# A change to a kernel

A Trainium2 kernel in raw Bass. Each change is traced through the code before it is run; then its result is given, and at the end why.

## The inputs

From the reference program:

~~~python
kernel_name = 'mk_gnn_preln_d1_gnn_r8_3a1a56'
_drawn_inputs = setup_inputs
def setup_inputs(seed: int=0):
    np.random.seed(seed)
    _w = jnp.asarray
    def _rec_inputs():
        import jax
        import jax.numpy as jnp
        _gk = jax.random.key(seed)
        x = -0.0009044 + 1 * jax.random.normal(jax.random.fold_in(_gk, 1), (12500, 32), jnp.float32)
        src = jax.random.randint(jax.random.fold_in(_gk, 2), (400000,), 0, 12500, jnp.int32)
        dst = jax.random.randint(jax.random.fold_in(_gk, 3), (400000,), 0, 12500, jnp.int32)
        _o = jnp.argsort(dst, stable=True)
        src = src[_o]
        dst = dst[_o]
        edge_attr_32 = 0.000196303 + 1.00016 * jax.random.normal(jax.random.fold_in(_gk, 11), (400000, 32), jnp.float32)
        return (x, src, dst, edge_attr_32)
    x, src, dst, edge_attr_32 = _rec_inputs()
    def _L0_gnn_setup():
        import jax, jax.numpy as jnp
        import numpy as np
        N_NODES = 6250
        N_EDGES = 100000
        X_DIM = 32
        E_DIM = 32
        HID = 64
        OUT = 32
        key = jax.random.key(seed)
        ks = jax.random.split(key, 6)
        x = jax.random.normal(ks[0], (N_NODES, X_DIM), dtype=jnp.float32)
        edge_index = jax.random.randint(ks[1], (2, N_EDGES), 0, N_NODES, dtype=jnp.int64)
        edge_attr = jax.random.normal(ks[2], (N_EDGES, E_DIM), dtype=jnp.float32)
        in_dim = 2 * X_DIM + E_DIM
        W1 = jax.random.normal(ks[3], (in_dim, HID), dtype=jnp.float32) * (1.0 / np.sqrt(in_dim))
        b1 = jnp.zeros((HID,), dtype=jnp.float32)
        W2 = jax.random.normal(ks[4], (HID, OUT), dtype=jnp.float32) * (1.0 / np.sqrt(HID))
        b2 = jnp.zeros((OUT,), dtype=jnp.float32)
        return {'x': x, 'edge_index': edge_index, 'edge_attr': edge_attr, 'W1': W1, 'b1': b1, 'W2': W2, 'b2': b2}
    _L0_gnn_all = _L0_gnn_setup()
    _L0_gnn_in = {k: v for k, v in _L0_gnn_all.items() if k in ('W1', 'b1', 'W2', 'b2')}
    del _L0_gnn_all
    return {'x': x, 'src': src, 'dst': dst, 'edge_attr_32': edge_attr_32, 'L0_gnn_W1': _L0_gnn_in['W1'], 'L0_gnn_b1': _L0_gnn_in['b1'], 'L0_gnn_W2': _L0_gnn_in['W2'], 'L0_gnn_b2': _L0_gnn_in['b2']}
def setup_inputs(seed=0):
    import zlib
    import numpy as np
    out = dict(_drawn_inputs(seed))
    spreads = {'L0_gnn_b1': (0.0, 0.1), 'L0_gnn_b2': (0.0, 0.1)}
    factors = {}
    for name, (base, spread) in spreads.items():
        noise = np.random.default_rng([zlib.crc32(name.encode()), seed]).standard_normal(out[name].shape)
        drawn = base * np.exp(spread * noise) if base else spread * noise
        out[name] = jnp.asarray(drawn.astype(out[name].dtype))
    for name, factor in factors.items():
        out[name] = (out[name] * factor).astype(out[name].dtype)
    return out
~~~

## The kernel

This version passes the check below. Parts that the changes do not touch are left out, as marked.

~~~python
from contextlib import ExitStack
import concourse.bass as bass
from concourse import mybir
F32, BF16, I16, I32, U32 = mybir.dt.float32, mybir.dt.bfloat16, mybir.dt.int16, mybir.dt.int32, mybir.dt.uint32
ALU = mybir.AluOpType
ACT = mybir.ActivationFunctionType
AX_X = mybir.AxisListType.X
N, E, F, HID = 12500, 400000, 32, 64
EPS = 1e-5
P = 128
A = 4
LANES = P // A
R = 16
BLK = LANES * R
assert LANES == F == 32
G = -(-E // (A * BLK))
while (E - G * BLK) % (A - 1):
    G += 1
LEN = G * BLK
S = (E - LEN) // (A - 1)
assert 0 < S <= LEN and (A - 1) * S + LEN == E
PN, NJ = 125, 100
assert PN * NJ == N
EP = E // PN
SEARCH = 640
BLOCKS = E // SEARCH
assert BLOCKS * SEARCH == E
HB = 5
NHB = NJ // HB
SLOTS = 4
PAIRS = (G - 1) // 2
assert G % 2 == 1 and PAIRS % 2 == 0
PICKS = 2
PARTS = 3
FOLD = 4
TILES = -(-N // (FOLD * P))
CT = 5
CHUNKS = TILES // CT
FOLD_BITS = FOLD.bit_length() - 1
assert CHUNKS * CT == TILES and N % FOLD == 0 and FOLD == 1 << FOLD_BITS and FOLD * F == P
RING = 2
assert PICKS * CHUNKS % RING == 0
PLACES = ((0, 2, 1), (0, 1, 1), (0, 2, 1), (0, 1, 1))
assert sum(map(sum, PLACES)) == PICKS * CHUNKS and PICKS == 2 and sum(map(sum, PLACES[:2])) == CHUNKS
PAD = 2 * SLOTS * BLK
ZCOL = 1000
ZDMAS = E * F // (P * ZCOL)
CLEARS_IN_FLIGHT, CLEARED_EARLY = 3, 4
assert ZDMAS * P * ZCOL == E * F
D = 16
def wait(eng, sem, v):
    if not isinstance(v, int) or v > 0:
        eng.wait_ge(sem, v)
def over_pairs(eng, first_group, pair):
    first_group()
    for half in range(2):
        pair(half, half, 1)
    with eng.Fori(0, PAIRS // 2 - 1) as i:
        for half in range(2):
            pair(i * 2 + (half + 2), half, i + 2)
def over_groups(eng, step):
    def pair(j, half, turn):
        for m in range(2):
            step(j * 2 + (m + 1), half * 2 + m, turn)
    over_pairs(eng, lambda: step(0, SLOTS - 1, 0), pair)
def before(g, slot, turn):
    return g - 1, (slot - 1) % SLOTS, turn - (slot == 0)
LAST = (G - 1, SLOTS - 1, PAIRS // 2)
def is_first(turn):
    return isinstance(turn, int) and turn == 0
def gathers_by(slot, turn):
    full = slot == SLOTS - 1
    if isinstance(turn, int) and turn <= 1:
        return (turn + full) * (R * D)
    return turn * ((R - PICKS) * D) + (PICKS * D + full * R * D)
def chunk_at(slot, place, m):
    return sum(map(sum, PLACES[:slot])) + sum(PLACES[slot][:place]) + m
def build(nc, x, src, dst, edge_attr, W1, b1, W2, b2, out):
    ctx = ExitStack()
    with ctx:
        def sb(name, shape, dt=F32):
            return ctx.enter_context(nc.sbuf_tensor(name, shape, dt))
        def bank(name):
            return ctx.enter_context(nc.psum_tensor(name, [P, 512], F32))
        def sem(name):
            return ctx.enter_context(nc.semaphore(name))
        src_pad = nc.dram_tensor("src_pad", [E + PAD], I32, kind="Internal").ap()
        h_dram = nc.dram_tensor("h_dram", [N, F], F32, kind="Internal").ap()
        dst_dram = nc.dram_tensor("dst_dram", [BLOCKS, SEARCH], I16, kind="Internal").ap()
        same_dram = nc.dram_tensor("same_dram", [E], BF16, kind="Internal").ap()
        first_rows = nc.dram_tensor("first_rows", [E + N, F], F32, kind="Internal").ap()
        run_max = nc.dram_tensor("run_max", [A * LEN + 1, F], F32, kind="Internal").ap()
        x_sb = sb("x_sb", [PN, NJ, F])
        h_sb = sb("h_sb", [PN, NJ, F])
        work_all = sb("work", [P, 2 * NJ * F])
        work = work_all[0:PN, :]
        table_f = work_all[:, NJ * F:NJ * F + TILES * P].rearrange("p (t f) -> p t f", f=P)
        centred = work[:, 0:NJ * F].rearrange("p (j f) -> p j f", f=F)
        squared = work[:, NJ * F:2 * NJ * F].rearrange("p (j f) -> p j f", f=F)
        out_sb = work[:, 0:NJ * F].rearrange("p (j f) -> p j f", f=F)
        mean = sb("mean", [PN, NJ])
        var = sb("var", [PN, NJ])
        std = sb("std", [PN, NJ])
        rstd = sb("rstd", [PN, NJ])
        node_i = sb("node_i", [PN, NJ], I32)
        node = sb("node", [PN, NJ])
        below_node = sb("below_node", [PN, NJ])
        coarse = sb("coarse", [PN, NJ])
        fine = sb("fine", [PN, NJ])
        ended = sb("ended", [PN, NJ])
        block = sb("block", [PN, NJ])
        first = sb("first", [PN, NJ])
        nxt = sb("nxt", [PN, NJ])
        empty = sb("empty", [PN, NJ])
        tmp = sb("tmp", [PN, NJ])
        scatter_at = sb("scatter_at", [PN, NJ])
        last = sb("last", [PN, NJ])
        gather_at = sb("gather_at", [PN, NJ])
        junk = sb("junk", [PN, 2, SEARCH], I16)
        signs = sb("signs", [PN, 2, BLOCKS], BF16)
        ends_i = sb("ends_i", [1, BLOCKS], I32)
        ends_f = sb("ends_f", [1, BLOCKS])
        ends = sb("ends", [PN, BLOCKS])
        search_ix = sb("search_ix", [PN, 2 * HB], U32)
        scatter_ix = sb("scatter_ix", [PN, 2 * HB], U32)
        scatter_h = sb("scatter_h", [PN, 2, HB, F])
        gather_ix = sb("gather_ix", [PN, 2 * HB], U32)
        gathered_max = sb("gathered_max", [PN, 2, HB, F])
        carry_part = sb("carry_part", [PN, HB, F])
        start_ix = sb("start_ix", [A, 1], U32)
        start_rows = sb("start_rows", [A, F])
        start_i = sb("start_i", [PN, A - 1], I32)
        start_node = sb("start_node", [PN, A - 1])
        at_start = sb("at_start", [PN, A - 1, NJ])
        carry = sb("carry", [PN, A - 1, F])
        dst_i = sb("dst_i", [PN, EP], I32)
        dst_16 = sb("dst_16", [PN, EP], I16)
        before_i = sb("before_i", [PN, 1], I32)
        same = sb("same", [PN, EP], BF16)
        table = sb("table", [P, TILES, PARTS, P], BF16)
        column_i = sb("column_i", [P, TILES], I32)
        column = sb("column", [P, TILES])
        fold = sb("fold", [P, 1])
        ident = sb("ident", [P, P])
        add_fold = sb("add_fold", [P, F])
        pick_i = sb("pick_i", [P, SLOTS, PICKS], I32)
        pick_f = sb("pick_f", [P, SLOTS, PICKS])
        pick_all = sb("pick_all", [P, SLOTS * P], I16)
        pick_column = sb("pick_column", [P, SLOTS * P], I16)
        pick_fold = sb("pick_fold", [P, SLOTS * P], I16)
        onehot = sb("onehot", [P, RING, CT, SLOTS * P], BF16)
        picked_rows = sb("picked_rows", [P, PICKS, SLOTS * P])
        ea_in = sb("ea_in", [P, SLOTS, R, F])
        first_in = sb("first_in", [P, SLOTS, R, F])
        block_rows = [t[0:PN].rearrange("p s r f -> p (s r f)").bitcast(I16)[:, 0:HB * SEARCH].rearrange("p (k e) -> p k e", k=HB)
                      for t in (ea_in, first_in)]
        ones = sb("ones", [1, PN])
        spread = sb("spread", [A, A, F], BF16)
        w1_x = sb("w1_x", [P, 2, 2, HID])
        w1_dst = sb("w1_dst", [P, 2, HID])
        w2_blk = sb("w2_blk", [P, 2, F])
        b1_col = sb("b1_col", [P, 1])
        b2_col = sb("b2_col", [P, 1])
        src_in = sb("src_in", [P, SLOTS, R, F])
        same_in = sb("same_in", [A, SLOTS, BLK], BF16)
        src_ix = sb("src_ix", [P, SLOTS, R], U32)
        x_t = sb("x_t", [P, 2, 2, BLK])
        dst_t = sb("dst_t", [P, 2, BLK])
        hid = sb("hid", [P, 2, 2, BLK])
        zeros = hid[:, :, :, :].rearrange("p b q e -> p (b q e)")[:, 0:ZCOL]
        v_t = sb("v_t", [P, 2, BLK])
        max_t = sb("max_t", [P, 2, BLK])
        max_out = sb("max_out", [P, SLOTS + 1, R, F])
        ps_same = [bank("ps_same0"), bank("ps_same1")]
        ps_hid = [bank("ps_hid0"), bank("ps_hid1")]
        ps_v = bank("ps_v")
        ps_all, ps_rows, ps_pick = bank("ps_all"), bank("ps_rows"), bank("ps_pick")
        ps_ends = [ps_rows, ps_pick]
        x_loaded, dst_loaded, ends_loaded = sem("x_loaded"), sem("dst_loaded"), sem("ends_loaded")
        weights_loaded, starts_loaded = sem("weights_loaded"), sem("starts_loaded")
        h_written, dst_written, same_written = sem("h_written"), sem("dst_written"), sem("same_written")
        rows_cleared = [sem(f"rows_cleared{c}") for c in range(CLEARS_IN_FLIGHT)]
        zero_row_written, start_rows_read, start_rows_written = sem("zero_row_written"), sem("start_rows_read"), sem("start_rows_written")
        next_shifted = sem("next_shifted")
        zeros_made, consts_made, numbers_made = sem("zeros_made"), sem("consts_made"), sem("numbers_made")
        ln_step, std_made, h_made = sem("ln_step"), sem("std_made"), sem("h_made")
        node_ready = sem("node_ready")
        dst_ready, same_made, ends_ready, ends_bcast, ends_copied = sem("dst_ready"), sem("same_made"), sem("ends_ready"), sem("ends_bcast"), sem("ends_copied")
        block_made = sem("block_made")
        coarse_done, search_staged, fine_done = sem("coarse_done"), sem("search_staged"), sem("fine_done")
        blocks_read = [sem("blocks_read0"), sem("blocks_read1")]
        place_step, first_made = sem("place_step"), sem("first_made")
        scatter_staged = sem("scatter_staged")
        scattered = [sem("scattered0"), sem("scattered1")]
        ea_loaded = [sem(f"ea_loaded{s}") for s in ("0", "1", "_first")]
        first_loaded = [sem(f"first_loaded{s}") for s in ("0", "1", "_first")]
        same_loaded = [sem(f"same_loaded{s}") for s in ("0", "1", "_first")]
        ix_loaded = [sem(f"ix_loaded{s}") for s in ("0", "1", "_first")]
        max_stored = [sem(f"max_stored{s}") for s in ("0", "1", "_first")]
        src_gathered = [sem(f"src_gathered{s}") for s in range(SLOTS)]
        gathers_begun, loads_begun = sem("gathers_begun"), sem("loads_begun")
        same_spread, first_turned, ea_turned, src_turned = sem("same_spread"), sem("first_turned"), sem("ea_turned"), sem("src_turned")
        dst_filled = sem("dst_filled")
        hid_summed = [sem("hid_summed0"), sem("hid_summed1")]
        hid_made = [sem("hid_made0"), sem("hid_made1")]
        v_summed, v_copied, max_scanned, max_turned = sem("v_summed"), sem("v_copied"), sem("max_scanned"), sem("max_turned")
        table_padded, table_loaded, table_step, src_padded = sem("table_padded"), sem("table_loaded"), sem("table_step"), sem("src_padded")
        picks_loaded, picks_converted, picks_spread, picks_ready = sem("picks_loaded"), sem("picks_converted"), sem("picks_spread"), sem("picks_ready")
        picks_split, onehot_made, onehot_used = sem("picks_split"), sem("onehot_made"), sem("onehot_used")
        rows_masked, rows_added, pick_placed = sem("rows_masked"), sem("rows_added"), sem("pick_placed")
        carry_loaded, gather_staged, final_step, final_done, out_written = sem("carry_loaded"), sem("gather_staged"), sem("final_step"), sem("final_done"), sem("out_written")
        max_gathered = [sem("max_gathered0"), sem("max_gathered1")]
        def by_group(t):
            return bass.AP(t.tensor, 0, [[S * F, A], [R * F, LANES], [BLK * F, G], [1, R * F]])
        ea_view = by_group(edge_attr)
        first_view = by_group(first_rows)
        src_view = bass.AP(src.tensor, 0, [[S, A], [R, LANES], [BLK, G], [1, R]]).bitcast(U32)
        padded_src_view = bass.AP(src_pad.tensor, 0, [[S, A], [R, LANES], [BLK, G + 2], [1, R]]).bitcast(U32)
        pick_view = bass.AP(src_pad.tensor, R - PICKS, [[S, A], [R, LANES], [BLK, G + 2 * SLOTS], [1, PICKS]])
        same_view = bass.AP(same_dram.tensor, 0, [[S, A], [BLK, G], [1, BLK]])
        max_view = run_max[0:A * LEN, :].rearrange("(a g p r) f -> a p g (r f)", a=A, g=G, p=LANES)
        dst_flat = dst.rearrange("(p e) -> p e", p=PN)
        def chunk(a):
            return slice(a * LANES, (a + 1) * LANES)
        block_ = ctx.enter_context(nc.Block())
        ea_rows = ea_in[:, :, :, :].rearrange("p s r f -> p s (r f)")
        first_rows_in = first_in[:, :, :, :].rearrange("p s r f -> p s (r f)")
        max_rows = max_out[:, :, :, :].rearrange("p s r f -> p s (r f)")
        def all_stored(eng):
            for half in range(2):
                eng.wait_ge(max_stored[half], A * D * PAIRS // 2)
            eng.wait_ge(max_stored[2], A * D)
        def all_cleared(eng):
            for c in range(CLEARS_IN_FLIGHT):
                eng.wait_ge(rows_cleared[c], D * len(range(c, ZDMAS, CLEARS_IN_FLIGHT)))
        def halves(eng, to, fr, sem_):
            cut = PN // 16 * 16
            for lo, hi in ((0, cut), (cut, PN)):
                eng.dma_start(to[lo:hi], fr[lo:hi]).then_inc(sem_, D)
        @block_.sync
        def _(sp):
            cleared = first_rows[0:E, :].rearrange("n f -> (n f)").rearrange("(z p c) -> z p c", p=P, c=ZCOL)
            def clear(z0, z1):
                for z in range(z0, z1):
                    wait(sp, rows_cleared[z % CLEARS_IN_FLIGHT], D * (z // CLEARS_IN_FLIGHT))
                    sp.dma_start(cleared[z], zeros[:, :]).then_inc(rows_cleared[z % CLEARS_IN_FLIGHT], D)
            def load(tile, view, loaded, g, count, which, slot, turned=0):
                for a in range(A):
                    sp.dma_start(tile[chunk((a + turned) % A), slot:slot + count],
                                 view[a, :, bass.ds(g, count), :]).then_inc(loaded[which], D)
            def load_picks(ahead):
                for a in range(A):
                    sp.dma_start(pick_i[chunk(a)], pick_view[a, :, bass.ds(ahead * SLOTS + (SLOTS + 1), SLOTS), :]).then_inc(picks_loaded, D)
            halves(sp, x_sb, x.rearrange("(p j) f -> p j f", p=PN), x_loaded)
            sp.dma_start(ends_i[:, :], dst.rearrange("(o b e) -> o b e", o=1, e=SEARCH)[:, :, SEARCH - 1],
                         allow_slow_non_contiguous=True).then_inc(ends_loaded, D)
            halves(sp, dst_i, dst_flat, dst_loaded)
            sp.dma_start(before_i[1:PN, :], dst_flat[0:PN - 1, EP - 1:EP],
                         allow_slow_non_contiguous=True).then_inc(dst_loaded, D)
            sp.dma_start(start_ix[:, :], bass.AP(dst.tensor, 0, [[S, A], [1, 1]]).bitcast(U32),
# ... lines 261 to 273 left out
            for a in range(2):
                sp.dma_start(w2_blk[a * HID:(a + 1) * HID, a, :], W2).then_inc(weights_loaded, D)
                sp.dma_start(b1_col[a * HID:(a + 1) * HID, :], b1.rearrange("(f o) -> f o", o=1)).then_inc(weights_loaded, D)
            sp.wait_ge(dst_ready, 1)
            halves(sp, dst_dram.rearrange("b e -> (b e)").rearrange("(p e) -> p e", p=PN), dst_16, dst_written)
            clear(0, CLEARED_EARLY)
            sp.wait_ge(h_made, 1)
            halves(sp, h_dram.rearrange("(p j) f -> p j f", p=PN), h_sb, h_written)
            sp.wait_ge(same_made, 3)
            halves(sp, same_dram.rearrange("(p e) -> p e", p=PN), same, same_written)
            sp.wait_ge(h_written, 2 * D)
            sp.wait_ge(table_padded, 1)
# ... lines 286 to 300 left out
            sp.dma_start(nxt[0:PN - 1, NJ - 1:NJ], first[1:PN, 0:1], allow_slow_non_contiguous=True).then_inc(next_shifted, D)
            sp.wait_ge(same_written, 2 * D)
            def load_rows(g, count, which, slot):
                wait(sp, ea_turned, (g - SLOTS + count) * 2)
                sp.sem_inc(loads_begun, 1)
                load(ea_rows, ea_view, ea_loaded, g, count, which, slot, turned=A // 2)
                if isinstance(g, int) and g == 0:
                    for s in scattered:
                        sp.wait_ge(s, D * HB * NHB // 2)
                wait(sp, max_scanned, g - SLOTS + count)
                sp.sem_inc(loads_begun, 1)
                sp.dma_start(same_in[:, slot:slot + count, :], same_view[:, bass.ds(g, count), :]).then_inc(same_loaded[which], D)
                load(first_rows_in, first_view, first_loaded, g, count, which, slot)
            def store(g, count, which, slot):
                sp.wait_ge(max_turned, g + count)
                sp.sem_inc(loads_begun, 1)
                for a in range(A):
                    sp.dma_start(max_view[a, :, bass.ds(g, count), :], max_rows[chunk(a), slot:slot + count, :]).then_inc(max_stored[which], D)
            def load_indices(g, half, turn):
                for slot in (half * 2, half * 2 + 1):
                    sp.wait_ge(src_gathered[slot], gathers_by(slot, turn - 1))
                    sp.sem_inc(loads_begun, 1)
                load(src_ix, padded_src_view, ix_loaded, g, 2, half, half * 2)
            def load_pair(j, half, turn):
                g = j * 2 + 1
                load_rows(g, 2, half, half * 2)
                if not isinstance(j, int):
                    load_indices(g + 2, 1 - half, turn + half)
                    store(g - 4, 2, half, half * 2)
                if half == 1:
                    sp.wait_ge(picks_converted, turn)
                    sp.sem_inc(loads_begun, 1)
                    load_picks(turn)
# ... lines 334 to 339 left out
            sp.dma_start(carry[:, :, :], bass.AP(run_max.tensor, S * F, [[0, PN], [LEN * F, A - 1], [1, F]])).then_inc(carry_loaded, D)
            with sp.Fori(0, NHB // 2) as i:
                sp.wait_ge(final_done, i * 2 + 2)
                cols = bass.ds(i * (2 * HB), 2 * HB)
# ... lines 344 to 347 left out
        def _(pool):
# ... lines 349 to 356 left out
            pool.wait_ge(consts_made, 5)
            pool.iota(column_i[:, :], pattern=[[P, TILES]], base=0, channel_multiplier=1).then_inc(numbers_made, 1)
            pool.affine_select(out=ident[:, :], in_=ident[:, :], compare_op=ALU.not_equal, fill=1.0,
                               base=0, pattern=[[-1, P]], channel_multiplier=1).then_inc(numbers_made, 1)
            pool.affine_select(out=spread[:, :, :], in_=spread[:, :, :], compare_op=ALU.not_equal, fill=1.0,
                               base=0, pattern=[[-1, A], [0, F]], channel_multiplier=1).then_inc(numbers_made, 1)
            def gather_group(g, slot, turn):
                pool.wait_ge(ix_loaded[2 if is_first(turn) else slot // 2], (A * D) * (1 if is_first(turn) else turn))
                wait(pool, src_turned, (g - SLOTS + 1) * 2)
                pool.sem_inc(gathers_begun, 1)
                for r in range(R if isinstance(g, int) else R - PICKS):
                    pool.indirect_dma_start(
                        out=src_in[:, slot, r, :], out_offset=None, in_=h_dram[:, :],
                        in_offset=bass.IndirectOffsetOnAxis(ap=src_ix[:, slot, r:r + 1], axis=0),
                    ).then_inc(src_gathered[slot], D)
            def read_blocks(hb, half):
                pool.wait_ge(search_staged, hb + 1)
                pool.sem_inc(gathers_begun, 1)
                for k in range(HB):
                    pool.indirect_dma_start(
                        out=block_rows[half][:, k, :], out_offset=None, in_=dst_dram[:, :],
                        in_offset=bass.IndirectOffsetOnAxis(ap=search_ix[:, half * HB + k:half * HB + k + 1], axis=0),
                    ).then_inc(blocks_read[half], D)
            pool.wait_ge(dst_written, 2 * D)
            for half in range(2):
                read_blocks(half, half)
# ... lines 383 to 388 left out
            gather_group(2, 1, 1)
            with pool.Fori(1, NHB // 2) as i:
                for half in range(2):
                    read_blocks(i * 2 + half, half)
            gather_group(3, 2, 1)
            pool.wait_ge(start_rows_written, D)
            all_cleared(pool)
            with pool.Fori(0, NHB // 2) as i:
                for half in range(2):
                    pool.wait_ge(scatter_staged, i * 2 + half + 1)
# ... lines 399 to 405 left out
            gather_group(4, 3, 1)
            with pool.Fori(0, PAIRS // 2 - 1) as i:
                for slot in range(SLOTS):
                    gather_group(i * SLOTS + (SLOTS + 1 + slot), slot, i + 2)
            all_stored(pool)
            pool.wait_ge(zero_row_written, D)
            with pool.Fori(0, NHB // 2) as i:
                for half in range(2):
                    pool.wait_ge(gather_staged, i * 2 + half + 1)
# ... lines 415 to 421 left out
        def _(act):
# ... lines 423 to 425 left out
            def count_blocks(j, buf):
                wait(act, coarse_done, j - 1)
                nc.scalar.activation(signs[:, buf, :], ends[:, :], ACT.Sign, bias=below_node[:, bass.ds(j, 1)], scale=-1.0,
                                     accum_out=coarse[:, bass.ds(j, 1)]).then_inc(coarse_done, 1)
# ... lines 430 to 433 left out
            act.wait_ge(dst_loaded, 3 * D)
            nc.scalar.copy(dst_16[:, :], dst_i[:, :]).then_inc(dst_ready, 1)
            act.dma_start(src_pad[0:E].rearrange("(p e) -> p e", p=P), src.rearrange("(p e) -> p e", p=P)).then_inc(src_padded, D)
            act.wait_ge(zeros_made, 1)
            act.dma_start(src_pad[E:E + PAD].rearrange("(p e) -> p e", p=P), zeros[:, 0:PAD // P].bitcast(I32)).then_inc(src_padded, D)
            with act.Fori(1, HB) as i:
                for buf in range(2):
                    count_blocks(i * 2 + buf, buf)
            act.wait_ge(ln_step, 7)
            nc.scalar.activation(std[:, :], var[:, :], ACT.Sqrt).then_inc(std_made, 1)
            with act.Fori(HB, NJ // 2) as i:
                for buf in range(2):
                    count_blocks(i * 2 + buf, buf)
# ... lines 447 to 474 left out
        def _(pe):
# ... lines 476 to 481 left out
            pe.wait_ge(ends_copied, 2)
            pe.wait_ge(table_step, 1 + 2 * FOLD + 2 * PARTS - 1)
            def look_up(slot, turn, place):
                for m in range(0 if is_first(turn) else PLACES[slot][place]):
# ... lines 486 to 489 left out
                    pe.wait_ge(onehot_made, (turn - 1) * (PICKS * CHUNKS) + (n + 1))
                    for t in range(CT):
                        for part in range(PARTS):
                            mm = nc.tensor.matmul(ps_rows[:, :], table[:, c * CT + t, part, :], onehot[:, n % RING, t, :],
                                                  start=(c + t + part == 0),
                                                  stop=(c == CHUNKS - 1 and t == CT - 1 and part == PARTS - 1))
                    mm.then_inc(onehot_used, 1)
            def layer_two(g, slot, turn, ahead=True):
# ... lines 498 to 511 left out
                    pe.wait_ge(picks_converted, turn + (1 - k))
                    wait(pe, picks_ready, batch)
                    for m in range(SLOTS):
                        mm = nc.tensor.matmul(ps_all[:, m * P:(m + 1) * P], pick_f[:, m, k:k + 1].broadcast_to([P, P]), ident[:, :],
                                              start=True, stop=True)
                    mm.then_inc(picks_spread, 1)
            def step(g, slot, turn):
                par = (slot + 1) % 2
                which, landed = (2, 1) if is_first(turn) else (slot // 2, turn)
                pe.wait_ge(same_loaded[which], landed * D)
                wait(pe, max_scanned, g - 1)
                nc.tensor.matmul(ps_same[par][:, :], spread[:, :, :].rearrange("k a f -> k (a f)"), same_in[:, slot, :],
                                 start=True, stop=True).then_inc(same_spread, 1)
                if not is_first(turn):
                    layer_two(*before(g, slot, turn))
                pe.wait_ge(dst_filled, g + 1)
                for q in range(2):
                    wait(pe, hid_made[q], g)
                    rows = slice(q * 2 * F, (q + 1) * 2 * F)
                    nc.tensor.matmul(ps_hid[q][:, :], w1_dst[rows, :, :].rearrange("k a h -> k (a h)"), dst_t[rows, par, :],
                                     start=True, stop=False)
                if slot == 0 and not isinstance(g, int):
                    pe.wait_ge(rows_masked, turn * 2 - 2)
                    for k in range(PICKS):
                        for a in range(A):
                            mm = nc.tensor.matmul(ps_pick[chunk(a), k * SLOTS * LANES:(k + 1) * SLOTS * LANES], add_fold[:, :],
                                                  picked_rows[:, k, :].rearrange("k (m a l) -> k m a l", m=SLOTS, a=A)[:, :, a, :],
                                                  start=True, stop=True)
                    mm.then_inc(rows_added, 1)
                look_up(slot, turn, 0)
                pe.wait_ge(ea_turned, 2 * g + 2)
                if not isinstance(g, int):
                    pe.wait_ge(pick_placed, (g - SLOTS) * 2)
                pe.wait_ge(src_turned, 2 * g + 2)
                for q in range(2):
                    nc.tensor.matmul(ps_hid[q][:, :], w1_x[:, q, :, :].rearrange("k a h -> k (a h)"), x_t[:, par, q, :],
                                     start=False, stop=True).then_inc(hid_summed[q], 1)
            over_groups(pe, step)
            layer_two(*LAST, ahead=False)
        @block_.vector
        def _(dve):
            V = nc.vector
            dve.wait_ge(ends_loaded, D)
            V.tensor_copy(ends_f[:, :], ends_i[:, :]).then_inc(ends_ready, 1)
            dve.wait_ge(numbers_made, 5)
            V.tensor_copy(node[:, :], node_i[:, :]).then_inc(node_ready, 1)
            dve.wait_ge(node_ready, 1)
            V.tensor_scalar(below_node[:, :], node[:, :], -0.5, None, ALU.add).then_inc(node_ready, 1)
            def stage_search(hb, half):
                cols = bass.ds(hb * HB, HB)
                dve.wait_ge(coarse_done, hb * HB + HB)
                V.tensor_scalar(ended[:, cols], coarse[:, cols], 0.5, BLOCKS / 2, ALU.mult, ALU.add).then_inc(block_made, 1)
                dve.wait_ge(block_made, hb + 1)
                V.tensor_scalar(search_ix[:, half * HB:(half + 1) * HB], ended[:, cols], float(BLOCKS - 1), None, ALU.min).then_inc(search_staged, 1)
            dve.wait_ge(x_loaded, 2 * D)
            V.tensor_reduce(mean[:, :], x_sb[:, :, :], AX_X, ALU.add).then_inc(ln_step, 1)
            dve.wait_ge(ln_step, 1)
            V.tensor_scalar(mean[:, :], mean[:, :], 1.0 / F, None, ALU.mult).then_inc(ln_step, 1)
            dve.wait_ge(ln_step, 2)
            V.tensor_tensor(centred, x_sb[:, :, :], mean[:, :].unsqueeze(2).broadcast_to([PN, NJ, F]), ALU.subtract).then_inc(ln_step, 1)
            dve.wait_ge(ln_step, 3)
            V.tensor_tensor(squared, centred, centred, ALU.mult).then_inc(ln_step, 1)
            dve.wait_ge(ln_step, 4)
            V.tensor_reduce(var[:, :], squared, AX_X, ALU.add).then_inc(ln_step, 1)
            dve.wait_ge(ln_step, 5)
            V.tensor_scalar(var[:, :], var[:, :], 1.0 / F, EPS, ALU.mult, ALU.add).then_inc(ln_step, 2)
            stage_search(0, 0)
            stage_search(1, 1)
            dve.wait_ge(std_made, 1)
            V.reciprocal(rstd[:, :], std[:, :]).then_inc(ln_step, 1)
            dve.wait_ge(ln_step, 8)
            V.scalar_tensor_tensor(out=h_sb[:, :, :], in0=centred, scalar=0.0,
                                   in1=rstd[:, :].unsqueeze(2).broadcast_to([PN, NJ, F]),
                                   op0=ALU.max, op1=ALU.mult).then_inc(h_made, 1)
            V.memset(table_f[:, TILES - 1, :], 0.0).then_inc(table_padded, 1)
            dve.wait_ge(dst_loaded, 3 * D)
            V.memset(before_i[0:1, :], -1).then_inc(same_made, 1)
            V.tensor_tensor(same[:, 1:EP], dst_i[:, 1:EP], dst_i[:, 0:EP - 1], ALU.is_equal).then_inc(same_made, 1)
            dve.wait_ge(same_made, 1)
            V.tensor_tensor(same[:, 0:1], dst_i[:, 0:1], before_i[:, :], ALU.is_equal).then_inc(same_made, 1)
            V.tensor_copy(column[:, :], column_i[:, :]).then_inc(table_step, 1)
            for q in range(FOLD):
                V.memset(fold[q * F:(q + 1) * F, :], float(q)).then_inc(table_step, 1)
                V.tensor_copy(add_fold[q * F:(q + 1) * F, :], ident[q * F:(q + 1) * F, q * F:(q + 1) * F]).then_inc(table_step, 1)
            dve.wait_ge(table_loaded, 2 * D)
            for part in range(PARTS):
                V.tensor_copy(table[:, :, part, :], table_f).then_inc(table_step, 1)
                dve.wait_ge(table_step, 2 + 2 * FOLD + 2 * part)
                if part < PARTS - 1:
                    V.tensor_tensor(table_f, table_f, table[:, :, part, :], ALU.subtract).then_inc(table_step, 1)
                    dve.wait_ge(table_step, 3 + 2 * FOLD + 2 * part)
            def count_below(hb, half, landed):
                dve.wait_ge(blocks_read[half], landed)
                for k in range(HB):
                    col = bass.ds(hb * HB + k, 1)
                    if k >= 2:
                        dve.wait_ge(fine_done, hb * HB + (k - 1))
                    V.tensor_scalar(junk[:, k % 2, :], block_rows[half][:, k, :], node[:, col], None, ALU.is_lt, ALU.add,
                                    accum_out=fine[:, col]).then_inc(fine_done, 1)
                dve.wait_ge(fine_done, hb * HB + HB)
            with dve.Fori(0, NHB // 2 - 1) as i:
                for half in range(2):
                    count_below(i * 2 + half, half, i * (D * HB) + D * HB)
                    stage_search(i * 2 + (half + 2), half)
            for half in range(2):
                count_below(NHB - 2 + half, half, D * HB * NHB // 2)
            V.tensor_scalar(block[:, :], ended[:, :], float(BLOCKS - 1), None, ALU.min).then_inc(block_made, 1)
            dve.wait_ge(block_made, NHB + 1)
            V.scalar_tensor_tensor(out=first[:, :], in0=block[:, :], scalar=float(SEARCH), in1=fine[:, :],
                                   op0=ALU.mult, op1=ALU.add).then_inc(first_made, 1)
            V.memset(nxt[:, NJ - 1:NJ], float(E)).then_inc(first_made, 1)
            dve.wait_ge(first_made, 2)
            V.tensor_copy(nxt[:, 0:NJ - 1], first[:, 1:NJ]).then_inc(first_made, 1)
            dve.wait_ge(first_made, 3)
            dve.wait_ge(next_shifted, D)
            V.tensor_tensor(empty[:, :], first[:, :], nxt[:, :], ALU.is_equal).then_inc(place_step, 1)
            V.scalar_tensor_tensor(out=tmp[:, :], in0=node[:, :], scalar=float(E), in1=first[:, :],
                                   op0=ALU.add, op1=ALU.subtract).then_inc(place_step, 1)
            dve.wait_ge(place_step, 2)
            V.tensor_tensor(tmp[:, :], tmp[:, :], empty[:, :], ALU.mult).then_inc(place_step, 1)
            dve.wait_ge(place_step, 3)
            V.tensor_tensor(scatter_at[:, :], tmp[:, :], first[:, :], ALU.add).then_inc(place_step, 1)
            dve.wait_ge(place_step, 4)
            def stage_scatter(hb, half, landed):
                if landed is not None:
                    dve.wait_ge(scattered[half], landed)
                V.tensor_copy(scatter_ix[:, half * HB:(half + 1) * HB], scatter_at[:, bass.ds(hb * HB, HB)]).then_inc(place_step, 1)
                V.tensor_copy(scatter_h[:, half, :, :], h_sb[:, bass.ds(hb * HB, HB), :]).then_inc(scatter_staged, 1)
            stage_scatter(0, 0, None)
            stage_scatter(1, 1, None)
            with dve.Fori(1, NHB // 2) as i:
                for half in range(2):
                    stage_scatter(i * 2 + half, half, i * (D * HB))
            base = 4 + NHB
            dve.wait_ge(place_step, base)
            V.tensor_scalar(last[:, :], nxt[:, :], -1.0, None, ALU.add).then_inc(place_step, 1)
            dve.wait_ge(place_step, base + 1)
            V.tensor_copy(gather_at[:, :], last[:, :]).then_inc(place_step, 1)
            dve.wait_ge(place_step, base + 2)
            for a in range(1, A):
                V.tensor_scalar(tmp[:, :], last[:, :], float(a * S), float(LEN - S), ALU.is_ge, ALU.mult).then_inc(place_step, 1)
                dve.wait_ge(place_step, base + 1 + 2 * a)
                V.tensor_tensor(gather_at[:, :], gather_at[:, :], tmp[:, :], ALU.add).then_inc(place_step, 1)
                dve.wait_ge(place_step, base + 2 + 2 * a)
            base += 2 * A
            V.tensor_scalar(tmp[:, :], gather_at[:, :], -1.0, float(A * LEN), ALU.mult, ALU.add).then_inc(place_step, 1)
            dve.wait_ge(place_step, base + 1)
            V.tensor_tensor(tmp[:, :], tmp[:, :], empty[:, :], ALU.mult).then_inc(place_step, 1)
            dve.wait_ge(place_step, base + 2)
            V.tensor_tensor(gather_at[:, :], gather_at[:, :], tmp[:, :], ALU.add).then_inc(place_step, 1)
            dve.wait_ge(starts_loaded, 2 * D)
            V.tensor_copy(start_node[:, :], start_i[:, :]).then_inc(place_step, 1)
            dve.wait_ge(place_step, base + 4)
            for a in range(A - 1):
                V.tensor_scalar(at_start[:, a, :], node[:, :], start_node[:, a:a + 1], None, ALU.is_equal).then_inc(place_step, 1)
            base += 4 + A - 1
            dve.wait_ge(place_step, base)
            def by_rows(t):
                return t.rearrange("p (l r) -> p r l", r=R)
            def compare(slot, turn, place):
                for m in range(0 if is_first(turn) else PLACES[slot][place]):
                    n = chunk_at(slot, place, m)
                    k, c = n // CHUNKS, n % CHUNKS
                    if c == 0:
                        batch = turn * 2 - (2 - k)
                        dve.wait_ge(picks_ready, batch + 1)
                        wait(dve, rows_masked, batch)
                        V.tensor_scalar(pick_column[:, :], pick_all[:, :], FOLD_BITS, None, ALU.logical_shift_right).then_inc(picks_split, 1)
                        V.tensor_scalar(pick_fold[:, :], pick_all[:, :], FOLD - 1, None, ALU.bitwise_and).then_inc(picks_split, 1)
                        dve.wait_ge(picks_split, batch * 2 + 2)
                    wait(dve, onehot_used, (turn - 1) * (PICKS * CHUNKS) + (n + 1 - RING))
                    for t in range(CT):
                        compared = V.tensor_scalar(onehot[:, n % RING, t, :], pick_column[:, :], column[:, c * CT + t:c * CT + t + 1],
                                                   None, ALU.is_equal)
                    compared.then_inc(onehot_made, 1)
            def mask_rows(batch, k):
                dve.wait_ge(onehot_used, batch * CHUNKS + CHUNKS)
                V.scalar_tensor_tensor(out=picked_rows[:, k, :], in0=pick_fold[:, :], scalar=fold[:, 0:1], in1=ps_rows[:, :],
                                       op0=ALU.is_equal, op1=ALU.mult).then_inc(rows_masked, 1)
            def find_max(g, slot, turn, ahead=True):
                par = (slot + 1) % 2
                if ahead:
                    compare(slot, turn, 2)
                dve.wait_ge(v_copied, g + 1)
                wait(dve, max_turned, g - 1)
                V.tensor_tensor_scan(max_t[:, par, :], ps_same[par][:, :], v_t[:, par, :],
                                     0.0 if isinstance(g, int) and g == 0 else max_t[:, 1 - par, BLK - 1:BLK],
                                     ALU.mult, ALU.max).then_inc(max_scanned, 1)
                dve.wait_ge(max_scanned, g + 1)
                V.transpose(max_out[:, SLOTS if is_first(turn) else slot, :, :], by_rows(max_t[:, par, :])).then_inc(max_turned, 1)
            def step(g, slot, turn):
                par = (slot + 1) % 2
                which, landed = (2, 1) if is_first(turn) else (slot // 2, turn)
                wait(dve, hid_summed[1], g - 1)
                dve.wait_ge(src_gathered[slot], gathers_by(slot, turn))
                turned = R if isinstance(g, int) else R - PICKS
                for q in range(2):
                    half = slice(q * P // 2, (q + 1) * P // 2)
                    V.transpose(by_rows(x_t[half, par, q, :])[:, 0:turned, :], src_in[half, slot, 0:turned, :]).then_inc(src_turned, 1)
                dve.wait_ge(ea_loaded[which], landed * (A * D))
                for q in range(2):
                    half = slice((1 - q) * P // 2, (2 - q) * P // 2)
                    V.transpose(by_rows(x_t[half, par, q, :]), ea_in[half, slot, :, :]).then_inc(ea_turned, 1)
                dve.wait_ge(first_loaded[which], landed * (A * D))
                V.transpose(by_rows(dst_t[:, par, :]), first_in[:, slot, :, :]).then_inc(first_turned, 1)
                dve.wait_ge(first_turned, g + 1)
                dve.wait_ge(same_spread, g + 1)
                V.tensor_tensor_scan(dst_t[:, par, :], ps_same[par][:, :], dst_t[:, par, :],
                                     0.0 if isinstance(g, int) and g == 0 else dst_t[:, 1 - par, BLK - 1:BLK],
                                     ALU.mult, ALU.max).then_inc(dst_filled, 1)
                if not is_first(turn):
                    find_max(*before(g, slot, turn))
                if slot == 0 and not isinstance(g, int):
                    mask_rows(turn * 2 - 3, 1)
                if slot == 2 and not is_first(turn):
                    wait(dve, rows_added, turn - 1)
                    mask_rows(turn * 2 - 2, 0)
                compare(slot, turn, 0)
                compare(slot, turn, 1)
                if not is_first(turn):
                    wait(dve, max_stored[slot // 2], (turn - 1) * (A * D))
                dve.wait_ge(hid_summed[1], g + 1)
                wait(dve, v_summed, g - 1)
                V.tensor_scalar(hid[:, par, 1, :], ps_hid[1][:, :], b1_col[:, 0:1], 0.0, ALU.add, ALU.max).then_inc(hid_made[1], 1)
            dve.wait_ge(weights_loaded, D * (4 * A + 4))
            over_groups(dve, step)
            find_max(*LAST, ahead=False)
            def stage_gather(hb, half):
                V.tensor_copy(gather_ix[:, half * HB:(half + 1) * HB], gather_at[:, bass.ds(hb * HB, HB)]).then_inc(gather_staged, 1)
            STEPS = 2 * A
            def finish(hb, half, landed):
                cols = bass.ds(hb * HB, HB)
                got = gathered_max[:, half, :, :]
                dve.wait_ge(max_gathered[half], landed)
                n = 0
                for a in range(A - 1):
                    V.tensor_tensor(carry_part[:, :, :], at_start[:, a, cols].unsqueeze(2).broadcast_to([PN, HB, F]),
                                    carry[:, a, :].unsqueeze(1).broadcast_to([PN, HB, F]), ALU.mult).then_inc(final_step, 1)
                    n += 1
                    dve.wait_ge(final_step, hb * (STEPS - 1) + n)
                    V.tensor_tensor(got, got, carry_part[:, :, :], ALU.max).then_inc(final_step, 1)
                    n += 1
                    dve.wait_ge(final_step, hb * (STEPS - 1) + n)
                V.tensor_tensor(got, got, h_sb[:, cols, :], ALU.max).then_inc(final_step, 1)
                n += 1
                dve.wait_ge(final_step, hb * (STEPS - 1) + n)
                V.tensor_tensor(out_sb[:, cols, :], got, x_sb[:, cols, :], ALU.add).then_inc(final_done, 1)
                dve.wait_ge(final_done, hb + 1)
            stage_gather(0, 0)
            stage_gather(1, 1)
            dve.wait_ge(carry_loaded, D)
            with dve.Fori(0, NHB // 2 - 1) as i:
                for half in range(2):
                    finish(i * 2 + half, half, i * (D * HB) + D * HB)
                    stage_gather(i * 2 + (half + 2), half)
            for half in range(2):
                finish(NHB - 2 + half, half, D * HB * NHB // 2)
_INS = ['x', 'src', 'dst', 'edge_attr_32', 'L0_gnn_W1', 'L0_gnn_b1', 'L0_gnn_W2', 'L0_gnn_b2']
_OUTS = [((N, F), 'float32')]
def kernel(**inputs):
    import numpy as _np
    import concourse.bacc as _bacc
    from concourse import mybir as _mybir
    from concourse.bass_utils import run_bass_kernel_spmd as _run
    nc = _bacc.Bacc("TRN2", target_bir_lowering=False, num_devices=1)
    arrays, args = {}, []
    for name in _INS:
        a = _np.ascontiguousarray(inputs[name])
        arrays[f"in_{name}_dram"] = a
        args.append(nc.dram_tensor(f"in_{name}_dram", a.shape, _mybir.dt.from_np(a.dtype), kind="ExternalInput").ap())
    for i, (shape, dtype) in enumerate(_OUTS):
        dt = _mybir.dt.from_np(_np.dtype(dtype))
        args.append(nc.dram_tensor(f"out_{i}_dram", shape, dt, kind="ExternalOutput").ap())
    build(nc, *args)
    r = _run(nc, [arrays], core_ids=[0])
    got = tuple(r.results[0][f"out_{i}_dram"] for i in range(len(_OUTS)))
    return got[0]
~~~

## The check

Each version is built for the chip and then run in the instruction-level simulator with its race detector on. The run must end, and the outputs must be finite and agree with the reference within bounds. A version can fail by a data race, a semaphore race, a deadlock, NaN or inf, wrong values, a read of memory that it has not written, or a refusal by the build. The simulator fills memory that was never written with NaN and refuses most reads of bytes that still belong to an earlier tile.

## Change 1, to the kernel above

~~~diff
--- before.py
+++ after.py
@@ -2,6 +2,7 @@
 import concourse.bass as bass
 from concourse import mybir
 F32, BF16, I16, I32, U32 = mybir.dt.float32, mybir.dt.bfloat16, mybir.dt.int16, mybir.dt.int32, mybir.dt.uint32
+F32R = mybir.dt.float32r
 ALU = mybir.AluOpType
 ACT = mybir.ActivationFunctionType
 AX_X = mybir.AxisListType.X
@@ -31,7 +32,7 @@
 PAIRS = (G - 1) // 2
 assert G % 2 == 1 and PAIRS % 2 == 0
 PICKS = 2
-PARTS = 3
+PARTS = 2
 FOLD = 4
 TILES = -(-N // (FOLD * P))
 CT = 5
@@ -133,11 +134,12 @@
         start_node = sb("start_node", [PN, A - 1])
         at_start = sb("at_start", [PN, A - 1, NJ])
         carry = sb("carry", [PN, A - 1, F])
-        dst_i = sb("dst_i", [PN, EP], I32)
-        dst_16 = sb("dst_16", [PN, EP], I16)
         before_i = sb("before_i", [PN, 1], I32)
-        same = sb("same", [PN, EP], BF16)
-        table = sb("table", [P, TILES, PARTS, P], BF16)
+        with nc.sbuf_tensor("dst_i", [PN, EP], I32) as dst_i, nc.sbuf_tensor("dst_16", [PN, EP], I16) as dst_16, \
+                nc.sbuf_tensor("same", [PN, EP], BF16) as same:
+            pass
+        onehot = sb("onehot", [P, RING, CT, SLOTS * P], F32R)
+        table = sb("table", [P, TILES, PARTS, P], F32R)
         column_i = sb("column_i", [P, TILES], I32)
         column = sb("column", [P, TILES])
         fold = sb("fold", [P, 1])
@@ -148,7 +150,6 @@
         pick_all = sb("pick_all", [P, SLOTS * P], I16)
         pick_column = sb("pick_column", [P, SLOTS * P], I16)
         pick_fold = sb("pick_fold", [P, SLOTS * P], I16)
-        onehot = sb("onehot", [P, RING, CT, SLOTS * P], BF16)
         picked_rows = sb("picked_rows", [P, PICKS, SLOTS * P])
         ea_in = sb("ea_in", [P, SLOTS, R, F])
         first_in = sb("first_in", [P, SLOTS, R, F])
@@ -593,6 +594,9 @@
             for q in range(FOLD):
                 V.memset(fold[q * F:(q + 1) * F, :], float(q)).then_inc(table_step, 1)
                 V.tensor_copy(add_fold[q * F:(q + 1) * F, :], ident[q * F:(q + 1) * F, q * F:(q + 1) * F]).then_inc(table_step, 1)
+            dve.wait_ge(dst_ready, 1)
+            dve.wait_ge(dst_written, 2 * D)
+            dve.wait_ge(same_written, 2 * D)
             dve.wait_ge(table_loaded, 2 * D)
             for part in range(PARTS):
                 V.tensor_copy(table[:, :, part, :], table_f).then_inc(table_step, 1)
~~~

### Trace

1. The hunks in order.
- Hunk 1 adds the name `F32R` for `float32r`.
- Hunk 2 sets `PARTS` from 3 to 2. It touches the shape of `table`, the split loop on the Vector engine, the `table_step` counts and the `part` loop in `look_up`.
- Hunk 3 opens and closes `dst_i`, `dst_16` and `same` in a `with ... pass`. It then allocates `onehot` and `table` in F32R after them.
- Hunk 4 removes the old BF16 `onehot`.
- Hunk 5 adds three Vector waits, on `dst_ready`, `dst_written` and `same_written`, before the wait on `table_loaded`.

2. `F32R` is used only in the two allocations. Both operands of the `look_up` matmul, `table[:, c * CT + t, part, :]` and `onehot[:, n % RING, t, :]`, change together, so no mixed pair of dtypes arises.

3. `PARTS` and the semaphore count. With `FOLD` = 4, `table_step` gets 1 from the `column` copy and 8 from the `fold` loop, making 9. For part 0 the copy gives 10, and the wait is 2 + 8 + 0 = 10. The subtract gives 11, and the wait is 3 + 8 + 0 = 11. For part 1 the copy gives 12, and the wait is 2 + 8 + 2 = 12. No subtract follows, because `part < PARTS - 1` is false. The PE waits for `1 + 2 * FOLD + 2 * PARTS - 1` = 1 + 8 + 4 - 1 = 12. The final value is exactly 12, so the PE starts after the last table write and does not hang.

4. The matmul group. `start=(c + t + part == 0)` is true only for the first of the 5 × 5 × 2 = 50 matmuls. `stop` needs `part == PARTS - 1`, so it falls on the last one. The output `ps_rows[:, :]` is 512 fp32, one bank. The stationary operand has 128 columns and the moving one 512. The Trainium skill (PSUM page) says that a float32r matmul forces the full column group. With M = 128 the written quadrants are all four anyway, so the cleared zone is unchanged.

5. Does the two-way split keep the values? Part 0 is `table_f` copied to float32r. The subtract leaves the residual in `table_f`, and part 1 is that residual. If the copy rounds, the residual holds what was lost and is rounded once more. If the copy does not round, the residual is zero. `onehot` holds 0.0 or 1.0, exact in any such format. Three BF16 parts carried about 24 bits. The Trainium skill does not state the mantissa width of float32r, but two parts cover at least twice that width. Every value is finite: the padded tile is zeroed by `V.memset(table_f[:, TILES - 1, :], 0.0)`. Only an unexpectedly narrow format could produce a large difference.

6. Are the new operands legal? `V.tensor_copy` writes F32R to SBUF. `V.tensor_scalar(... ALU.is_equal)` reads I16 with an fp32 `[P, 1]` scalar and writes F32R. `V.tensor_tensor` reads fp32 `table_f` and F32R `table` and writes fp32. All are 4-byte elements at 4-byte steps in SBUF. The Vector engine computes in fp32 and converts on the way in and out. Both matmul operands are produced by instructions whose output dtype is float32r, rather than by a bitcast of raw fp32 bytes. `picked_rows` and `ps_rows` stay fp32.

7. Space. `dst_i` is 3200 × 4 = 12800 B, `dst_16` 6400 B and `same` 6400 B, together 25600 B. `onehot` is now 2 × 5 × 512 × 4 = 20480 B, formerly 10240. `TILES` = ceil(12500 / 512) = 25, so `table` is 25 × 2 × 128 × 4 = 25600 B, formerly 25 × 3 × 128 × 2 = 19200. The old sum is 25600 + 19200 + 10240 = 55040 B. With the freed bytes reused the new one is 46080 B, which is 8960 B less. Without reuse it would be 71680 B. Leaving the context deallocates a tensor, and the new tensors are allocated right after it.

8. The overlay. Taking offsets from the start of `dst_i`, `dst_i` is 0–12800, `dst_16` 12800–19200 and `same` 19200–25600. `onehot` is 0–20480 and `table` 20480–46080. So `onehot` covers `dst_i`, `dst_16` and the first 1280 B of `same`. `table` covers the last 5120 B of `same`. Each old access must end before the Vector engine writes either.

9. Old accesses to `same`. The writers are the two Vector compares that, with the `before_i` memset, bring `same_made` to 3. The reader is `halves(sp, same_dram..., same, same_written)`, issued after `sp.wait_ge(same_made, 3)`. Its two DMAs each add D = 16. The Vector wait on `same_written` for 32 needs the full count of both. Nothing else shown adds to that semaphore. By the Trainium skill's DMA page, the full increment of all DMAs on a semaphore means their data has landed, so the reads of `same` are over. The first table write follows that wait.

10. Old accesses to `dst_i`. The DMAs into it are covered by `dst_loaded` at 3 × D, on which both ScalarE and the Vector engine wait. ScalarE reads it in `nc.scalar.copy(dst_16[:, :], dst_i[:, :])`, which increments `dst_ready` on completion, and the Vector engine waits for 1. The Vector engine's own reads are the two compares. Queue order alone should not be relied on, but `same_written` at 32 implies `same_made` at 3, so both had completed.

11. Old accesses to `dst_16`. It is written by the ScalarE copy and read by the two DMAs on `dst_written`. The new wait is for 32, the sum of both. Pool reads `dst_dram`, not `dst_16`. Some lines on sync, Pool and ScalarE are left out; no printed line reads these three buffers later.

12. Could the new waits close a cycle? `dst_ready` needs only `dst_loaded` and earlier ScalarE work, partly left out. `dst_written` follows it on sync. Then `clear(0, CLEARED_EARLY)` needs `rows_cleared` at 16 for z = 3, raised by the clear of z = 0. `h_made` is incremented before the new waits in Vector order, and so are all three `same_made` increments. Sync issues the `same` DMAs before waiting for `h_written` and `table_padded`. The printed path to `same_written` needs no later Vector instruction, and `table_loaded` was already waited for afterwards. No cycle appears.

13. First writes and reads of the new buffers. In `compare`, the first batch starts at turn 1, after the table loop in Vector order, so `onehot` is written after the new waits too. The PE waits on `onehot_made` for n + 1 before using entry `n % RING`. The Vector engine waits on `onehot_used` before rewriting a ring entry: at turn 1 and n = 2 the wait is for 0 + 2 + 1 - 2 = 1, the release of entry 0. At n = 9 it waits for 8. That pacing depends on chunks, not on `PARTS`: the increment `mm.then_inc(onehot_used, 1)` comes after both parts.

14. Weighing. The riskiest new access is the first write to `table` and `onehot` over the bytes of `dst_i`, `dst_16` and `same`. `dve.wait_ge(same_written, 2 * D)`, together with `dst_ready` and `dst_written`, closes it. Counts, group flags and finite values hold. What remains is possible rather than certain: a builder rule on float32r or on a closed tensor still in use, and the float32r rounding. The forecast is that the version passes.

Verdict before the run: it passes the check (chance of passing: 81 in 100).

### Result

The version passed the check. It also gave the right result on a Trainium2 chip.

## Why change 1 passed

A near version failed with a data race:

~~~text
RaceCondition: Single-core race (core 0)
WRITE(table) without proper synchronization with prior op READ(same) that updates same_written to 16, but this WRITE only waited on same_written >= 0. The prior op is SDMA packets on HWDGE queue of SP (qSPDynamicHW) engines 0,1,2,3,4,5,6,7,8,9,10,11,12,13,14,15 (#44 on engine 0).
Prior Instruction I-102 :  SP DMACopy wait:S[same_made]>=3 out=[dt.bfloat16@same_dram_set:[[3200, 112], [1, 3200]]] in=[dt.bfloat16@same_set:[[3200, 112], [1, 3200]]] queue=qSPDynamicHW mode=Copy oob_is_err=True cce_op=AluOpType.bypass single_packet=False ant_dge_precooked=True  update:S[same_written]+=16
[cut]
~~~

From that version to this one:

~~~diff
--- before.py
+++ after.py
@@ -595,4 +595,7 @@
                 V.memset(fold[q * F:(q + 1) * F, :], float(q)).then_inc(table_step, 1)
                 V.tensor_copy(add_fold[q * F:(q + 1) * F, :], ident[q * F:(q + 1) * F, q * F:(q + 1) * F]).then_inc(table_step, 1)
+            dve.wait_ge(dst_ready, 1)
+            dve.wait_ge(dst_written, 2 * D)
+            dve.wait_ge(same_written, 2 * D)
             dve.wait_ge(table_loaded, 2 * D)
             for part in range(PARTS):
@@ -735,7 +738,4 @@
                 wait(dve, v_summed, g - 1)
                 V.tensor_scalar(hid[:, par, 1, :], ps_hid[1][:, :], b1_col[:, 0:1], 0.0, ALU.add, ALU.max).then_inc(hid_made[1], 1)
-            dve.wait_ge(dst_ready, 1)
-            dve.wait_ge(dst_written, 2 * D)
-            dve.wait_ge(same_written, 2 * D)
             dve.wait_ge(weights_loaded, D * (4 * A + 4))
             over_groups(dve, step)
~~~

The risk lies in reused bytes. Closing the `with` frees `dst_i`, `dst_16` and `same`, 25600 B in all. If placed in allocation order, `onehot` covers bytes 0 to 20480 and `table` 20480 to 46080, so `table` lies on the last 5120 B of `same`. The message confirms that `table` and `same` overlap.

The last reads of `same` are the two DMAs of `halves(sp, same_dram..., same, same_written)`. In the near version the wait for them stood just before `over_groups(dve, step)`, after the split loop. The first `V.tensor_copy(table[:, :, part, :], table_f)` could therefore run while I-102 still read `same`. The checker reported `WRITE(table)` against `READ(same)` with `same_written >= 0`. The wait on `table_loaded` did not stand in for it here: the near version had that wait before the first `table` write too, and its message still names the pair.

Here `dve.wait_ge(same_written, 2 * D)` precedes the first `table` write and needs 32, both DMAs. `dst_ready` covers ScalarE's read of `dst_i`, `dst_written` the DMA reads of `dst_16`, and `same_written`, through `same_made`, the Vector compares that read `dst_i`. All three waits stand before `onehot`, whose writes come later in `compare` and were already behind the waits in the near version. In the kernel before the change, separate live allocations gave the protection. The near version was not run on the chip as far as shown.

The trace in hindsight. The forecast was right. Steps 8 and 9 decided it: they place the last 5120 B of `same` under `table` and name the wait for 32 that comes before its first write, which is exactly the pair in the near version's message. Steps 10 to 12 close the ScalarE copy, the `dst_16` reads and a possible cycle. One sentence of step 6 is false: it calls all operands 4-byte elements, though the compare reads the 2-byte I16 `pick_column`. The verdict does not rest on it. Recounted: `table_step` ends at 12, a group has 50 matmuls, and the bytes are 55040 before and 46080 after. Step 5 guessed at the float32r width and step 8 at the placement; steps 11 and 12 leaned on partly unseen queues. The result settles that two F32R parts are accurate enough, that the build accepts the operands and the closed tensors, and that nothing hangs.

To carry over. When a new tensor is allocated over bytes freed by a closed `with`, find every new tensor that covers them and check that every old access to those bytes is covered (a DMA read, as here, by a full-count wait) before that tensor's first write, not merely before the main loop.
